# A change to a kernel

A Trainium2 kernel in raw Bass. Each change is traced through the code before it is run; then its result is given, and at the end why.

## The inputs

From the reference program:

~~~python
kernel_name = 'mk_adaln_ffn_d2_seqx_r4_870a35'
~~~

The reference program's inputs, by name, type and shape:

~~~text
x: float32 [4, 512, 512]
fside_BxSxS_0: float32 [4, 512, 512]
cond_512: float32 [4, 128]
L0_cond_w: float32 [512]
L0_cond_u: float32 [512]
L0_ffn_gate_w: float32 [16, 512]
L0_ffn_w1: float32 [16, 352, 512]
L0_ffn_w2: float32 [16, 512, 352]
L0_ffn_w3: float32 [16, 352, 512]
L0_ffn_sw1: float32 [704, 512]
L0_ffn_sw2: float32 [512, 704]
L0_ffn_sw3: float32 [704, 512]
L1_cond_w: float32 [512]
L1_cond_u: float32 [512]
L1_ffn_w1: float32 [2048, 512]
L1_ffn_b1: float32 [2048]
L1_ffn_ln_g: float32 [2048]
L1_ffn_ln_b: float32 [2048]
L1_ffn_w2: float32 [512, 2048]
L1_ffn_b2: float32 [512]
~~~

## The kernel

This version passes the check below. Parts that the changes do not touch are left out, as marked.

~~~python
from contextlib import ExitStack
import concourse.bass as bass
from concourse import mybir
P = 128
F32 = mybir.dt.float32
F32R = mybir.dt.float32r
BF16 = mybir.dt.bfloat16
I32 = mybir.dt.int32
ALU = mybir.AluOpType
ACT = mybir.ActivationFunctionType
AX_X = mybir.AxisListType.X
B, T, C = 4, 512, 512
CK = C // P
TT = T // P
NT = B * TT
# ... lines 16 to 20 left out
INNER = 2048
IK = INNER // P
# ... lines 23 to 25 left out
NPIECE = C * INNER // P // PIECE
ROUND = 12582912.0
EPS = 1e-5
def ds(i, n=1):
    return bass.ds(i, n)
def f32(ap):
    return ap.bitcast(F32)
def build(nc, xT, kT, x, cond, wu, gate, sw13, sw2, w13, w2, w1p, w2p, b1, lng, lnb, b2, out,
          xslots, yslots, yshared, upto=5):
    with ExitStack() as ctx:
# ... lines 36 to 49 left out
        def place(offset, tensors):
            got = []
            for name, shape, dt in tensors:
                got.append(at(name, shape, dt, offset))
                offset += size(shape, dt) + (-size(shape, dt) % 64)
            return got, offset
# ... lines 56 to 67 left out
        wscale = keep("wscale", [P, 2], F32)
# ... lines 69 to 73 left out
        Y = region(2 * C * 4)
        assert top[0] <= nc.sbuf_usable_end, (top[0], nc.sbuf_usable_end)
        ratio = at("ratio", [P, NT, C], F32, Bx)
        (w1q, w2q), _ = place(W, [("w1q", [P, NPIECE, PIECE], BF16), ("w2q", [P, NPIECE, PIECE], BF16)])
        y_sb = at("y_sb", [P, 2, C], F32, Y)
        def wkv_buffers(tag, at_):
            bufs, _ = place(at_, [
# ... lines 81 to 95 left out
        with ExitStack() as st:
            s = Sems(st, "c")
            (cond_sb, ea, tf, dfac), _ = place(A, [
# ... lines 99 to 120 left out
            def _(act):
# ... lines 122 to 125 left out
                act.activation(ea[:], ea[:], ACT.Exp, scale=-1.0).then_inc(s["exp_w"], 1)
                act.wait_ge(s["cond_sum"], 1)
                act.activation(tf[:], ps_c[:, 0:B], ACT.Exp, scale=-1.0).then_inc(s["exp_s"], 1)
            @block.vector
            def _(dve):
                dve.wait_ge(s["exp_s"], 1)
                dve.tensor_scalar(tf[:], tf[:], 1.0, None, ALU.add).then_inc(s["tf"], 1)
# ... lines 133 to 135 left out
                dve.tensor_scalar(dfac[:], tf[:], 0.5, 0.5, ALU.mult, ALU.add).then_inc(s["tf"], 1)
                dve.tensor_scalar(ofac[:], tf[:], 0.2, 0.8, ALU.mult, ALU.add).then_inc(s["tf"], 1)
                dve.wait_ge(s["tf"], 3)
                dve.wait_ge(s["exp_w"], 2)
                for b in range(B):
                    dve.tensor_scalar(decay[:, :, b, :], ea[:], dfac[:, b:b + 1], None, ALU.mult).then_inc(s["decay"], 1)
        def wkv(layer, s, bufs):
            k_in, x_in, ev, uv, fw, bw, mixed = bufs
            with_x = layer == 0
            def load(sp, b, c, first):
# ... lines 146 to 149 left out
                sp.dma_start(k_in[:, p], kT[ds(b), c].rearrange("a p t -> p (a t)")).then_inc(s[f"k_in{p}"], 16)
                if with_x:
                    if not first:
                        sp.wait_ge(s["mixed_ready"], u - 1)
                    sp.dma_start(x_in[:, p], xT[ds(b), c].rearrange("a p t -> p (a t)")).then_inc(s[f"x_in{p}"], 16)
            def landed(b, c):
                return 16 * (2 * b + c // 2 + 1)
            def prep_dve(dve, b, c):
# ... lines 158 to 160 left out
                dve.tensor_scalar(uv[:, p, 1], k_in[:, p], wu_sb[:, 2 * layer + 1, c:c + 1], 30.0,
                                  ALU.add, ALU.min).then_inc(s["uk_clipped"], 1)
            def prep_act(act, b, c):
# ... lines 164 to 168 left out
                if with_x:
                    act.wait_ge(s[f"x_in{p}"], landed(b, c))
                    act.activation(x_in[:, p], x_in[:, p], ACT.Exp, scale=-1.0).then_inc(s["ex"], 1)
                    act.wait_ge(s["ex"], 2 * u + 1)
                    act.activation(x_in[:, p], x_in[:, p], ACT.Copy, bias=1.0).then_inc(s["ex"], 1)
            def prep_pool(pool, b, c):
                p, u = c % 2, CK * b + c
                pool.wait_ge(s["ek_ready"], u + 1)
                pool.tensor_tensor(ev[:, p, 0], ev[:, p, 1], k_in[:, p], ALU.mult).then_inc(s["ev_ready"], 1)
                pool.wait_ge(s["eu_ready"], u + 1)
                pool.tensor_tensor(uv[:, p, 0], uv[:, p, 1], k_in[:, p], ALU.mult).then_inc(s["uv_ready"], 1)
            def mix_dve(dve, b, c, first):
                p, u = c % 2, CK * b + c
                d = decay[:, layer, ds(b), c]
                steps = 8
# ... lines 184 to 186 left out
                for j in range(2):
                    dve.tensor_tensor_scan(fw[:, j], d.to_broadcast([P, T]), ev[:, p, j], 0.0,
                                           ALU.mult, ALU.add).then_inc(s["step"], 1)
                for j in range(2):
                    dve.tensor_tensor_scan(bw[:, j, ::-1], d.to_broadcast([P, T]), ev[:, p, j, ::-1], 0.0,
                                           ALU.mult, ALU.add).then_inc(s["step"], 1)
                dve.wait_ge(s["step"], steps * u + 4)
                dve.scalar_tensor_tensor(out=fw[:, :, 0:T - 1], in0=bw[:, :, 1:T], scalar=d, in1=fw[:, :, 0:T - 1],
                                         op0=ALU.mult, op1=ALU.add).then_inc(s["step"], 1)
                dve.wait_ge(s["uv_ready"], u + 1)
                dve.wait_ge(s["step"], steps * u + 5)
                dve.tensor_tensor(fw[:], fw[:], uv[:, p], ALU.add).then_inc(s["step"], 1)
                dve.wait_ge(s["step"], steps * u + 6)
                if with_x:
                    dve.wait_ge(s["ex"], 2 * u + 2)
                    dve.scalar_tensor_tensor(out=fw[:, 1], in0=fw[:, 1], scalar=1e-8, in1=x_in[:, p],
                                             op0=ALU.max, op1=ALU.mult).then_inc(s["step"], 1)
                else:
                    dve.tensor_scalar(fw[:, 1], fw[:, 1], 1e-8, None, ALU.max).then_inc(s["step"], 1)
                dve.wait_ge(s["step"], steps * u + 7)
                dve.reciprocal(fw[:, 1], fw[:, 1]).then_inc(s["step"], 1)
                dve.wait_ge(s["step"], steps * u + 8)
# ... lines 209 to 212 left out
                dve.scalar_tensor_tensor(out=mixed[:, p], in0=fw[:, 0], scalar=ofac[:, ds(b)], in1=fw[:, 1],
                                         op0=ALU.mult, op1=ALU.mult).then_inc(s["mixed_ready"], 1)
# ... lines 215 to 218 left out
        with ExitStack() as st:
# ... lines 220 to 223 left out
            (s13h, s13l, s2h, s2l), _ = place(A, [
                ("s13h", [P, 2, CK, SF], F32R), ("s13l", [P, 2, CK, SF], F32R),
                ("s2h", [P, SFT, C], F32R), ("s2l", [P, SFT, C], F32R)])
            (xh, xl), _ = place(Bx, [("xh", [P, 2, CK, T], F32R), ("xl", [P, 2, CK, T], F32R)])
            (hh, hl), _ = place(Ch, [("hh", [P, SFT, T], F32R), ("hl", [P, SFT, T], F32R)])
# ... lines 229 to 232 left out
            (th, hf), hend = place(hbase, [("th", [P, T], F32), ("hf", [P, T], F32)])
# ... lines 234 to 248 left out
            def _(sp):
# ... lines 250 to 260 left out
                def store(b, t):
                    y = TT * b + t
                    sp.wait_ge(s["y_evicted"], y + 1)
                    sp.dma_start(yshared[ds(y)].rearrange("a p n -> p (a n)"), y_sb[:, t % 2]).then_inc(s[f"y_out{t % 2}"], 16)
# ... lines 265 to 277 left out
            def _(pool):
                def x_lo(b, c):
                    u = CK * b + c
                    pool.wait_ge(s["x_hi"], u + 1)
                    pool.tensor_tensor(xl[:, ds(b % 2), c].rearrange("p a t -> p (a t)"), mixed[:, c % 2],
                                       f32(xh[:, ds(b % 2), c].rearrange("p a t -> p (a t)")), ALU.subtract).then_inc(s["x_lo"], 1)
# ... lines 284 to 310 left out
            def _(act):
                def x_hi(b, c, first):
# ... lines 313 to 316 left out
                    act.activation(xh[:, ds(b % 2), c].rearrange("p a t -> p (a t)"), mixed[:, c % 2], ACT.Copy).then_inc(s["x_hi"], 1)
                    act.wait_ge(s["turned"], u + 1)
                    act.activation(tok[:, ds(TT * b, TT), c * P:(c + 1) * P], ps_t[:], ACT.Copy).then_inc(s["tok_ready"], 1)
                def hidden(b, f, first):
# ... lines 321 to 323 left out
                    act.activation(th[0:r], ps_u[0:r, f % 2, 0], ACT.Tanh, scale=0.5).then_inc(s["tanh"], 1)
# ... lines 325 to 327 left out
                    act.activation(hh[0:r, f], hf[0:r], ACT.Copy).then_inc(s["h_hi"], 1)
                def evict(b, t, first):
# ... lines 330 to 333 left out
                    act.activation(y_sb[:, t % 2], ps_y[:, t % 2], ACT.Copy).then_inc(s["y_evicted"], 1)
                prep_act(act, 0, 0)
                for c in range(CK):
                    if c + 1 < CK:
                        prep_act(act, 0, c + 1)
                    for n in range(cut[c], cut[c + 1]):
                        _, hi, _, rows, cols = pieces[n]
                        act.wait_ge(s[f"piece_in{n % 4}"], 16 * (n // 4 + 1))
                        act.activation(hi, stage[0:rows, n % 4, 0:cols], ACT.Copy).then_inc(s["piece_hi"], 1)
# ... lines 343 to 363 left out
            def _(dve):
                def hidden(b, f, first):
# ... lines 366 to 368 left out
                    dve.scalar_tensor_tensor(out=th[0:r], in0=th[0:r], scalar=1.0, in1=ps_u[0:r, f % 2, 0],
                                             op0=ALU.add, op1=ALU.mult).then_inc(s["silu"], 1)
# ... lines 371 to 373 left out
                    dve.scalar_tensor_tensor(out=hf[0:r], in0=th[0:r], scalar=0.5, in1=ps_u[0:r, f % 2, 1],
                                             op0=ALU.mult, op1=ALU.mult).then_inc(s["hidden"], 1)
                def logits(b):
                    dve.wait_ge(s["mixed_read"], CK * (b + 1))
                    dve.tensor_copy(probs[:, ds(TT * b, TT), :], ps_lg).then_inc(s["logits_read"], 1)
# ... lines 379 to 400 left out
            def _(pe):
# ... lines 402 to 417 left out
                def up(b, f, first):
# ... lines 419 to 424 left out
                    for w in range(2):
                        for c in range(CK):
                            hi, lo = s13h[:, w, c, f * P:f * P + r], s13l[:, w, c, f * P:f * P + r]
                            rh = xh[:, ds(b % 2), c].rearrange("p a t -> p (a t)")
                            rl = xl[:, ds(b % 2), c].rearrange("p a t -> p (a t)")
# ... lines 430 to 468 left out
        with ExitStack() as st:
# ... lines 470 to 473 left out
            (raw, shifted), _ = place(A + 40960, [
                ("raw", [P, 2, PIECE], F32), ("shifted", [P, 2, PIECE], F32)])
            tables, _ = place(Ch, [
# ... lines 477 to 511 left out
            def _(pool):
# ... lines 513 to 529 left out
                pool.wait_ge(s["wscale"], 1)
                for m in range(NW):
# ... lines 532 to 537 left out
                    pool.tensor_scalar(shifted[:, m % 2], raw[:, m % 2], winv[:, layer_w:layer_w + 1], -1.0,
                                       ALU.mult, ALU.max).then_inc(s["scaled"], 1)
                    pool.wait_ge(s["scaled"], m + 1)
                    pool.tensor_scalar(shifted[:, m % 2], shifted[:, m % 2], 1.0, ROUND,
                                       ALU.min, ALU.add).then_inc(s["rounded"], 1)
                pool.wait_ge(s["scattered"], 16 * NT * TOPK)
            @block.scalar
            def _(act):
                for m in range(NW):
                    act.wait_ge(s[f"raw_in{m % 2}"], 16 * (m // 2 + 1))
                    act.activation(shifted[:, m % 2], raw[:, m % 2], ACT.Abs,
                                   accum_out=abs_sum[:, m:m + 1]).then_inc(s["abs_summed"], 1)
# ... lines 550 to 553 left out
                for u in range(CK * B):
# ... lines 555 to 560 left out
                    act.activation(wq, shifted[:, m % 2], ACT.Copy, bias=-ROUND).then_inc(s["ternary"], 1)
                    act.wait_ge(s["turned"], u + 1)
                    act.activation(ratio[:, TT * b:TT * b + TT, c * P:(c + 1) * P], ps_t[:], ACT.Copy).then_inc(s["tok_ready"], 1)
# ... lines 564 to 584 left out
            def _(dve):
# ... lines 586 to 594 left out
                step(dve.tensor_reduce(top_[:], probs[:], AX_X, ALU.max))
# ... lines 596 to 598 left out
                step(dve.tensor_reduce(top_[:], probs[:], AX_X, ALU.add))
                step(dve.reciprocal(top_[:], top_[:]))
                step(dve.tensor_tensor(probs[:], probs[:], over_experts(top_[:]), ALU.mult))
                dve.wait_ge(s["tables"], 5)
                for k in range(TOPK):
                    step(dve.tensor_reduce(weight[:, k], probs[:], AX_X, ALU.max))
                    step(dve.tensor_tensor(cand[:], probs[:], over_experts(weight[:, k]), ALU.is_equal))
                    step(dve.tensor_tensor(cand[:], cand[:], over_tiles(index16[:]), ALU.mult))
                    step(dve.tensor_reduce(top_[:], cand[:], AX_X, ALU.min))
                    step(dve.tensor_tensor(chosen[:, k], over_tiles(index16[:]), over_experts(top_[:]), ALU.is_equal))
                    if k == 0:
                        step(dve.scalar_tensor_tensor(out=probs[:], in0=chosen[:, k], scalar=-2.0, in1=probs[:],
                                                      op0=ALU.mult, op1=ALU.add))
                dve.tensor_tensor(mask[:], chosen[:, 0], chosen[:, 1], ALU.add).then_inc(s["mask"], 1)
# ... lines 613 to 616 left out
                step(dve.tensor_reduce(blocks[:], many[:], AX_X, ALU.add))
                step(dve.tensor_tensor_scan(ends[:], ones[:, 0:E], blocks[:], 0.0, ALU.mult, ALU.add))
                step(dve.tensor_tensor(first_[:], ends[:], blocks[:], ALU.subtract))
                step(dve.tensor_scalar(first_[:], first_[:], float(P), None, ALU.mult))
                step(dve.tensor_tensor(rank[:], ps_r[:], over_tiles(first_[:]), ALU.add))
                for k in range(TOPK):
                    step(dve.tensor_tensor(cand[:], chosen[:, k], rank[:], ALU.mult))
                    step(dve.tensor_reduce(slotf[:, k], cand[:], AX_X, ALU.add))
# ... lines 625 to 627 left out
                step(dve.tensor_reduce(owner[:], past[:], AX_X, ALU.add))
                step(dve.tensor_scalar(block_expert[:], owner[:], float(E - 1), None, ALU.min))
                dve.wait_ge(s["abs_total"], 1)
                step(dve.tensor_reduce(wtotal[:], ps_w[:, 0:NW].rearrange("p (l n) -> p l n", l=2), AX_X, ALU.add))
                step(dve.tensor_scalar(wscale[:], wtotal[:], 1.0 / (C * INNER), 1e-5, ALU.mult, ALU.max))
                dve.reciprocal(winv[:], wscale[:]).then_inc(s["wscale"], 1)
# ... lines 634 to 639 left out
        with ExitStack() as st:
            s = Sems(st, "e")
            NU, ND = CK, FT
            (wuh, wul, wdh, wdl), end = place(A, [
                ("wuh", [P, 2, CK, 2 * F], F32R), ("wul", [P, 2, CK, 2 * F], F32R),
                ("wdh", [P, 2, FT, C], F32R), ("wdl", [P, 2, FT, C], F32R)])
            (rawu, rawd, rows_in, hid, gatev), end = place(Ch, [
# ... lines 647 to 649 left out
            (ah, al, bh, bl), _ = place(D, [
# ... lines 651 to 669 left out
            def _(sp):
                def body(i, p, one_before, two_before):
                    if two_before:
                        sp.wait_ge(s["x_turned"], i - 1)
                    sp.dma_start(rows_in[:, p], xslots[ds(i * P, P)]).then_inc(s[f"rows_in{p}"], 16)
                    e = sp.value_load(block_expert[0:1, ds(i)], min_val=0, max_val=E - 1)
                    for j in range(NU):
                        if one_before:
                            sp.wait_ge(s["wu_lo"], NU * (i - 1) + j + 1)
                        sp.dma_start(rawu[:, j], w13[ds(e), j].rearrange("a p n -> p (a n)")).then_inc(s[f"wu_in{j}"], 16)
                    for j in range(ND):
                        if one_before:
                            sp.wait_ge(s["wd_lo"], ND * (i - 1) + j + 1)
                        sp.dma_start(rawd[0:rows(j), j], w2[ds(e), j * P:j * P + rows(j)].rearrange("a p n -> p (a n)")).then_inc(s[f"wd_in{j}"], 16)
# ... lines 684 to 692 left out
            def split_up_act(act, i, p, two_before):
                for j in range(NU):
# ... lines 695 to 697 left out
                    act.activation(wuh[:, p, j], rawu[:, j], ACT.Copy).then_inc(s["wu_hi"], 1)
            def split_down_act(act, i, p, two_before):
                for j in range(ND):
# ... lines 701 to 704 left out
                    act.activation(wdh[0:r, p, j], rawd[0:r, j], ACT.Copy).then_inc(s["wd_hi"], 1)
            @block.scalar
            def _(act):
                def a_hi(i, p, two_before):
# ... lines 709 to 711 left out
                    act.activation(ah[:, p], ps_x[:], ACT.Copy).then_inc(s["a_hi"], 1)
                def b_hi(i, first):
# ... lines 714 to 716 left out
                    act.activation(bh[:], ps_h[:, 0:FT], ACT.Copy).then_inc(s["b_hi"], 1)
                def evict(i, p, two_before):
# ... lines 719 to 721 left out
                    act.activation(y_sb[:, p], ps_o[:, p], ACT.Copy).then_inc(s["y_evicted"], 1)
                    act.wait_ge(s["y_evicted"], i + 1)
                    act.dma_start(yslots[ds(i * P, P)], y_sb[:, p]).then_inc(s[f"y_out{p}"], 16)
# ... lines 725 to 746 left out
            def _(dve):
                def a_lo(i, p):
                    dve.wait_ge(s["a_hi"], i + 1)
                    dve.tensor_tensor(al[:, p], ps_x[:], f32(ah[:, p]), ALU.subtract).then_inc(s["a_lo"], 1)
                def b_lo(i):
                    dve.wait_ge(s["b_hi"], i + 1)
                    dve.tensor_tensor(bl[:], ps_h[:, 0:FT], f32(bh[:]), ALU.subtract).then_inc(s["b_lo"], 1)
                def w_lo(i, p):
                    for j in range(NU):
                        dve.wait_ge(s["wu_hi"], NU * i + j + 1)
                        dve.tensor_tensor(wul[:, p, j], rawu[:, j], f32(wuh[:, p, j]), ALU.subtract).then_inc(s["wu_lo"], 1)
                def body(i, p, one_before, two_before):
                    last = type(i) is int and i == NBLK - 1
                    if one_before:
                        b_lo(i - 1)
                    if not last:
                        a_lo(i + 1, 1 - p)
                        w_lo(i + 1, 1 - p)
                    dve.wait_ge(s["silu"], i + 1)
                    if one_before:
                        dve.wait_ge(s["h_turned"], i)
                    dve.tensor_tensor(hid[:, 0:F], gatev[:], ps_3[:, 0:F], ALU.mult).then_inc(s["hidden"], 1)
                dve.memset(hid[:, F:FT * P], 0.0).then_inc(s["padded"], 1)
                a_lo(0, 0)
                w_lo(0, 0)
                every_block(dve, body)
                b_lo(NBLK - 1)
            @block.tensor
            def _(pe):
                def turn_x(i, p, first):
                    pe.wait_ge(s[f"rows_in{p}"], 8 * (i - p) + 16)
                    if not first:
                        pe.wait_ge(s["a_lo"], i)
                    for c in range(CK):
                        last = pe.transpose(ps_x[:, c], rows_in[:, p, c * P:(c + 1) * P], ident[:])
                    last.then_inc(s["x_turned"], 1)
                def turn_h(i, first):
                    pe.wait_ge(s["hidden"], i + 1)
                    if not first:
                        pe.wait_ge(s["b_lo"], i)
                    for f in range(FT):
                        last = pe.transpose(ps_h[:, f], hid[:, f * P:(f + 1) * P], ident[:])
                    last.then_inc(s["h_turned"], 1)
                def up(i, p):
                    pe.wait_ge(s["a_lo"], i + 1)
                    for c in range(CK):
                        pe.wait_ge(s["wu_lo"], NU * i + c + 1)
                        for w, ps in enumerate((ps_1, ps_3)):
                            hi, lo = wuh[:, p, c, w * F:(w + 1) * F], wul[:, p, c, w * F:(w + 1) * F]
                            for n, (l_, r_) in enumerate(((ah, hi), (ah, lo), (al, hi))):
                                last = pe.matmul(ps[:, 0:F], l_[:, p, c], r_, start=(c == 0 and n == 0),
                                                 stop=(c == CK - 1 and n == 2))
                    last.then_inc(s["up_done"], 1)
                def down(i, p, two_before):
                    pe.wait_ge(s["b_lo"], i + 1)
                    pe.wait_ge(s["wd_lo"], ND * (i + 1))
                    if two_before:
                        pe.wait_ge(s["y_evicted"], i - 1)
                    for f in range(FT):
                        r = rows(f)
                        for n, (l_, r_) in enumerate(((bh, wdh), (bh, wdl), (bl, wdh))):
                            last = pe.matmul(ps_o[:, p], l_[0:r, f], r_[0:r, p, f], start=(f == 0 and n == 0),
                                             stop=(f == FT - 1 and n == 2))
                    last.then_inc(s["down_done"], 1)
                def body(i, p, one_before, two_before):
                    if not (type(i) is int and i == NBLK - 1):
                        turn_x(i + 1, 1 - p, False)
                    if one_before:
                        turn_h(i - 1, type(i) is int and i == 1)
                    up(i, p)
                    if one_before:
                        down(i - 1, 1 - p, type(i) is not int or i >= 3)
                pe.wait_ge(s["padded"], 1)
                turn_x(0, 0, True)
                every_block(pe, body)
                turn_h(NBLK - 1, False)
                down(NBLK - 1, (NBLK - 1) % 2, True)
        if upto < 4:
            return
        def wait(eng, sem, value):
            if type(value) is not int or value > 0:
# ... lines 828 to 836 stand in the diff
                ("ya", [P, 2, C], F32), ("yb", [P, 2, C], F32), ("ysh", [P, 2, C], F32),
                ("xin", [P, 2, C], F32), ("sig", [P, 2, C], F32)])
            assert end <= D
            (square, inv, rstd1), _ = place(D, [("square", [P, C], F32), ("inv", [P, NT], F32), ("rstd1", [P, NT], F32)])
            block = st.enter_context(nc.Block())
            @block.sync
            def _(sp):
                for t in range(NT):
                    p = t % 2
                    wait(sp, s["summed"], 3 * (t - 1))
                    sp.dma_start(ysh[:, p], yshared[t]).then_inc(s[f"rows_in{p}"], 16)
                    sp.dma_start(xin[:, p], x[t]).then_inc(s[f"rows_in{p}"], 16)
            @block.gpsimd
            def _(pool):
                pool.memset(half[:], -0.5).then_inc(s["half"], 1)
                for t in range(NT):
                    p = t % 2
                    wait(pool, s["summed"], 3 * (t - 1))
                    for k, dst in enumerate((ya, yb)):
                        pool.indirect_dma_start(dst[:, p], None, yslots, bass.IndirectOffsetOnAxis(
                            ap=slot[:, k, t:t + 1], axis=0)).then_inc(s[f"gathered{p}"], 16)
                pool.wait_ge(s["mean_square"], 1)
                pool.wait_ge(s["half"], 1)
                pool.tensor_tensor(rstd1[:], ssq[:], half[:], ALU.pow).then_inc(s["rstd"], 1)
            @block.scalar
            def _(act):
                for t in range(NT):
                    p = t % 2
                    act.wait_ge(s["summed"], 3 * t + 3)
                    wait(act, s["mixed"], t - 1)
                    act.activation(sig[:, p], x1[:, t], ACT.Sigmoid).then_inc(s["sigmoid"], 1)
                    if t:
                        act.wait_ge(s["mixed"], t)
                        wait(act, s["squared"], t - 1)
                        act.activation(square[:], z1[:, t - 1], ACT.Square, accum_out=ssq[:, t - 1:t]).then_inc(s["squared"], 1)
                act.wait_ge(s["mixed"], NT)
                act.wait_ge(s["squared"], NT - 1)
                act.activation(square[:], z1[:, NT - 1], ACT.Square, accum_out=ssq[:, NT - 1:NT]).then_inc(s["squared"], 1)
            @block.vector
            def _(dve):
                def mix(t):
                    dve.wait_ge(s["sigmoid"], t + 1)
                    dve.tensor_tensor(z1[:, t], sig[:, t % 2], ratio[:, t], ALU.mult).then_inc(s["mixed"], 1)
                    dve.wait_ge(s["mixed"], t + 1)
                    dve.tensor_reduce(amax1[:, t:t + 1], z1[:, t], AX_X, ALU.max, apply_absolute_value=True).then_inc(s["amax"], 1)
                for t in range(NT):
                    p = t % 2
                    dve.wait_ge(s[f"rows_in{p}"], 32 * (t // 2 + 1))
                    dve.tensor_tensor(x1[:, t], xin[:, p], ysh[:, p], ALU.add).then_inc(s["summed"], 1)
                    dve.wait_ge(s[f"gathered{p}"], 32 * (t // 2 + 1))
                    for k, rows_ in enumerate((ya, yb)):
                        dve.wait_ge(s["summed"], 3 * t + 1 + k)
                        dve.scalar_tensor_tensor(out=x1[:, t], in0=rows_[:, p], scalar=weight[:, k, t:t + 1], in1=x1[:, t],
                                                 op0=ALU.mult, op1=ALU.add).then_inc(s["summed"], 1)
                    if t:
                        mix(t - 1)
                mix(NT - 1)
                dve.wait_ge(s["squared"], NT)
                dve.tensor_scalar(ssq[:], ssq[:], 1.0 / C, EPS, ALU.mult, ALU.add).then_inc(s["mean_square"], 1)
                dve.wait_ge(s["rstd"], 1)
                dve.wait_ge(s["amax"], NT)
                dve.tensor_tensor(amax1[:], amax1[:], rstd1[:], ALU.mult).then_inc(s["stat"], 1)
                dve.wait_ge(s["stat"], 1)
                dve.tensor_scalar(amax1[:], amax1[:], 1e-5, None, ALU.max).then_inc(s["stat"], 1)
                dve.wait_ge(s["stat"], 2)
                dve.tensor_scalar(alpha[:], amax1[:], wscale[:, 0:1], 1.0 / 127.0, ALU.mult, ALU.mult).then_inc(s["stat"], 1)
                dve.reciprocal(inv[:], amax1[:]).then_inc(s["stat"], 1)
                dve.wait_ge(s["stat"], 4)
                dve.scalar_tensor_tensor(out=quant1[:], in0=inv[:], scalar=127.0, in1=rstd1[:],
                                         op0=ALU.mult, op1=ALU.mult).then_inc(s["stat"], 1)
        if upto < 5:
            return
        with ExitStack() as st:
            s = Sems(st, "f")
            big, end = place(Bx, [
                ("b1_sb", [P, INNER], F32), ("lng_sb", [P, INNER], F32), ("lnb_sb", [P, INNER], F32),
                ("b2_sb", [P, C], F32), ("pre", [P, 2, INNER], F32), ("hid5", [P, 2, INNER], F32),
                ("moved", [P, INNER], F32), ("junk", [P, INNER], BF16), ("hq", [P, INNER], BF16),
                ("hqT", [P, IK, P], BF16), ("moved1", [P, C], F32), ("xq", [P, C], BF16),
                ("xqT", [P, 2, CK, P], BF16), ("out_sb", [P, 2, C], F32)])
# ... lines 917 to 923 stand in the diff
            ps_k = st.enter_context(nc.psum_tensor("ps_k", [P, 2, IK // 2, P], BF16))
            ps_z = st.enter_context(nc.psum_tensor("ps_z", [P, C], F32))
            block = st.enter_context(nc.Block())
            def there(t):
                return type(t) is not int or 0 <= t < NT
            def every_step(eng, step):
                for t in (-1, 0, 1):
                    step(t, t % 2)
                with eng.Fori(1, NT // 2 - 1) as j:
                    step(2 * j, 0)
                    step(2 * j + 1, 1)
                for t in (NT - 2, NT - 1, NT, NT + 1):
                    step(t, t % 2)
            @block.sync
            def _(sp):
                for dst, src, n in ((b1_sb, b1, INNER), (lng_sb, lng, INNER), (lnb_sb, lnb, INNER), (b2_sb, b2, C)):
                    sp.dma_start(dst[:], src.to_broadcast([P, n])).then_inc(s["rows_in"], 16)
                def step(t, p):
                    if there(t - 1):
                        sp.wait_ge(s["out_ready"], 2 * (t - 1) + 2)
                        sp.dma_start(out[ds(t - 1)].rearrange("a p n -> p (a n)"), out_sb[:, 1 - p]).then_inc(s[f"out{1 - p}"], 16)
                for t in range(1, 3):
                    step(t, t % 2)
                with sp.Fori(1, NT // 2) as j:
                    step(2 * j + 1, 1)
                    step(2 * j + 2, 0)
                for p in range(2):
# ... lines 951 to 981 stand in the diff
                    step(2 * j, 0)
                    step(2 * j + 1, 1)
            @block.scalar
            def _(act):
                def step(t, p):
                    if there(t + 1):
                        wait(act, s["xq"], t + 1)
                        act.activation(moved1[:], z1[:, ds(t + 1)].rearrange("p a n -> p (a n)"), ACT.Copy, bias=ROUND,
                                       scale=quant1[:, ds(t + 1)]).then_inc(s["moved1"], 1)
                    if there(t):
# ... lines 992 to 1009 stand in the diff
                        act.activation(hqT[:], ps_k[:].rearrange("p a k n -> p (a k) n"), ACT.Copy).then_inc(s["hqT"], 1)
                every_step(act, step)
            @block.vector
            def _(dve):
                def step(t, p):
                    if there(t):
                        dve.wait_ge(s["up_done"], t + 1)
                        wait(dve, s["gelu"], t - 1)
                        dve.scalar_tensor_tensor(out=pre[:, p], in0=ps_i[:], scalar=alpha[:, ds(t)], in1=b1_sb[:],
# ... lines 1019 to 1025 stand in the diff
                        dve.scalar_tensor_tensor(out=pre[:, p], in0=hid5[:, p], scalar=1.0, in1=pre[:, p],
                                                 op0=ALU.add, op1=ALU.mult).then_inc(s["silu2"], 1)
# ... lines 1028 to 1037 stand in the diff
                        dve.tensor_scalar(xq[:], moved1[:], ROUND, None, ALU.subtract).then_inc(s["xq"], 1)
                        dve.wait_ge(s["x_turned"], t + 2)
                        wait(dve, s["up_done"], t)
                        dve.tensor_copy(xqT[:, 1 - p], ps_q[:]).then_inc(s["xqT"], 1)
                    if there(t - 1):
                        dve.wait_ge(s["moved"], t)
                        wait(dve, s["h_turned"], t - 1)
                        dve.tensor_scalar(hq[:], moved[:], ROUND, None, ALU.subtract).then_inc(s["hq"], 1)
                    if there(t - 2):
# ... lines 1047 to 1053 stand in the diff
                        dve.tensor_tensor(out_sb[:, p], out_sb[:, p], b2_sb[:], ALU.add).then_inc(s["out_ready"], 1)
                dve.wait_ge(s["rows_in"], 64)
                every_step(dve, step)
            @block.tensor
            def _(pe):
                def step(t, p):
                    if there(t + 1):
                        pe.wait_ge(s["xq"], t + 2)
                        wait(pe, s["xqT"], t + 1)
                        for c in range(CK):
                            last = pe.transpose(ps_q[:, c], xq[:, c * P:(c + 1) * P], ident_b[:])
                        last.then_inc(s["x_turned"], 1)
                        pe.wait_ge(s["xqT"], t + 2)
                        wait(pe, s["pre"], t + 1)
                        for n in range(INNER // C):
                            for c in range(CK):
                                last = pe.matmul(ps_i[:, n * C:(n + 1) * C], xqT[:, 1 - p, c],
                                                 w1q[:, 2 * c + n // 2, (n % 2) * C:(n % 2 + 1) * C], start=c == 0, stop=c == CK - 1)
                        last.then_inc(s["up_done"], 1)
                    if there(t - 1):
                        pe.wait_ge(s["hq"], t)
                        wait(pe, s["hqT"], t - 1)
                        for k in range(IK):
                            last = pe.transpose(ps_k[:, k // 8, k % 8], hq[:, k * P:(k + 1) * P], ident_b[:])
                        last.then_inc(s["h_turned"], 1)
                        pe.wait_ge(s["hqT"], t)
                        wait(pe, s["out_ready"], 2 * (t - 2) + 1)
                        for k in range(IK):
                            last = pe.matmul(ps_z[:], hqT[:, k], w2q[:, k // 2, (k % 2) * C:(k % 2 + 1) * C],
                                             start=k == 0, stop=k == IK - 1)
                        last.then_inc(s["down_done"], 1)
                every_step(pe, step)
def laid_out(inputs):
    import numpy as np
    def a(name):
        return np.asarray(inputs[name])
    def by_channel(v):
        return v.reshape(B, T, CK, P).transpose(0, 2, 3, 1)
    def column(v):
        return v.reshape(CK, P).T
    def up_weights(w1, w3):
        return np.concatenate([w1, w3], axis=-2).swapaxes(-1, -2).reshape(*w1.shape[:-2], CK, P, -1)
    arrays = {
        "xT": by_channel(a("x")),
        "kT": by_channel(a("fside_BxSxS_0")),
        "x": a("x").reshape(NT, P, C),
        "cond": a("cond_512").T,
        "wu": np.stack([column(a(n)) for n in ("L0_cond_w", "L0_cond_u", "L1_cond_w", "L1_cond_u")], axis=1),
        "gate": a("L0_ffn_gate_w").T.reshape(CK, P, E).transpose(1, 0, 2),
        "sw13": np.stack([a("L0_ffn_sw1").T.reshape(CK, P, SF), a("L0_ffn_sw3").T.reshape(CK, P, SF)]),
        "sw2": a("L0_ffn_sw2").T,
        "w13": up_weights(a("L0_ffn_w1"), a("L0_ffn_w3")),
        "w2": a("L0_ffn_w2").swapaxes(1, 2),
        "w1p": a("L1_ffn_w1").T.reshape(CK, P, 2, PIECE).transpose(0, 2, 1, 3).reshape(NPIECE, P, PIECE),
        "w2p": a("L1_ffn_w2").T.reshape(NPIECE, 2, P, C).transpose(0, 2, 1, 3).reshape(NPIECE, P, PIECE),
        "b1": a("L1_ffn_b1").reshape(1, INNER),
        "lng": a("L1_ffn_ln_g").reshape(1, INNER),
        "lnb": a("L1_ffn_ln_b").reshape(1, INNER),
        "b2": a("L1_ffn_b2").reshape(1, C),
    }
    return {n: np.ascontiguousarray(v) for n, v in arrays.items()}
def kernel(**inputs):
    import concourse.bacc as bacc
    from concourse.bass_utils import run_bass_kernel_spmd
    nc = bacc.Bacc("TRN2", target_bir_lowering=False, num_devices=1)
    arrays = laid_out(inputs)
    args = [nc.dram_tensor(n, v.shape, F32, kind="ExternalInput").ap() for n, v in arrays.items()]
    args.append(nc.dram_tensor("out", (NT, P, C), F32, kind="ExternalOutput").ap())
    args.append(nc.dram_tensor("xslots", (SLOTS, C), F32, kind="Internal").ap())
    args.append(nc.dram_tensor("yslots", (SLOTS, C), F32, kind="Internal").ap())
    args.append(nc.dram_tensor("yshared", (NT, P, C), F32, kind="Internal").ap())
    build(nc, *args)
    got = run_bass_kernel_spmd(nc, [arrays], core_ids=[0])
    return got.results[0]["out"].reshape(B, T, C)
~~~

## The check

Each version is built for the chip and then run in the instruction-level simulator with its race detector on. The run must end, and the outputs must be finite and agree with the reference within bounds. A version can fail by a data race, a semaphore race, a deadlock, NaN or inf, wrong values, a read of memory that it has not written, or a refusal by the build. The simulator fills memory that was never written with NaN and refuses most reads of bytes that still belong to an earlier tile.

## Change 1, to the kernel above

~~~diff
--- before.py
+++ after.py
@@ -828,9 +828,10 @@
                 eng.wait_ge(sem, value)
         (x1, z1), end = place(A, [("x1", [P, NT, C], F32), ("z1", [P, NT, C], F32)])
         assert end <= Bx
-        (alpha, quant1, ssq, amax1, half, minus1), _ = place(Y, [
+        (alpha, quant1, ssq, amax1, half, minus1, consts), _ = place(Y, [
             ("alpha", [P, NT], F32), ("quant1", [P, NT], F32), ("ssq", [P, NT], F32),
-            ("amax1", [P, NT], F32), ("half", [P, NT], F32), ("minus1", [P, NT], F32)])
+            ("amax1", [P, NT], F32), ("half", [P, NT], F32), ("minus1", [P, NT], F32),
+            ("consts", [P, 6], F32)])
         with ExitStack() as st:
             s = Sems(st, "g")
             (ya, yb, ysh, xin, sig), end = place(Ch, [
@@ -917,7 +918,7 @@
             b1_sb, lng_sb, lnb_sb, b2_sb, pre, hid5, moved, junk, hq, hqT, moved1, xq, xqT, out_sb = big
             assert end <= W, (end, W)
             (gsum, negmu, vsum, rstd, hsum, r2, amax2, m2, inv2, quant2, beta), end = place(W + 32768, [
-                (n, [P, NT], F32) for n in ("gsum", "negmu", "vsum", "rstd", "hsum", "r2", "amax2", "m2", "inv2",
+                (n, [P, 2], F32) for n in ("gsum", "negmu", "vsum", "rstd", "hsum", "r2", "amax2", "m2", "inv2",
                                             "quant2", "beta")])
             ps_q = st.enter_context(nc.psum_tensor("ps_q", [P, CK, P], BF16))
             ps_i = st.enter_context(nc.psum_tensor("ps_i", [P, INNER], F32))
@@ -951,31 +952,45 @@
                     sp.wait_ge(s[f"out{p}"], 16 * NT // 2)
             @block.gpsimd
             def _(pool):
-                def col(v, t):
-                    return v[:, ds(t)]
+                def tiny(out_, a, b, op, name):
+                    pool.tensor_tensor(out_, a, b, op).then_inc(s[name], 1)
+                def const(n):
+                    return consts[:, n:n + 1]
                 def step(t, p):
-                    if there(t):
-                        pool.wait_ge(s["gelu"], t + 1)
-                        pool.tensor_scalar(col(negmu, t), col(gsum, t), -1.0 / INNER, None, ALU.mult).then_inc(s["negmu"], 1)
-                        pool.wait_ge(s["var"], t + 1)
-                        pool.tensor_scalar(col(vsum, t), col(vsum, t), 1.0 / INNER, EPS, ALU.mult, ALU.add).then_inc(s["tiny"], 1)
-                        pool.wait_ge(s["tiny"], 5 * t + 1)
-                        pool.tensor_tensor(col(rstd, t), col(vsum, t), half[:, 0:1], ALU.pow).then_inc(s["rstd"], 1)
-                    if there(t):
-                        pool.wait_ge(s["hsq"], t + 1)
-                        pool.tensor_scalar(col(hsum, t), col(hsum, t), 1.0 / INNER, EPS, ALU.mult, ALU.add).then_inc(s["tiny"], 1)
-                        pool.wait_ge(s["tiny"], 5 * t + 2)
-                        pool.tensor_tensor(col(r2, t), col(hsum, t), half[:, 0:1], ALU.pow).then_inc(s["tiny"], 1)
-                        pool.wait_ge(s["tiny"], 5 * t + 3)
-                        pool.wait_ge(s["amax"], t + 1)
-                        pool.tensor_scalar(col(m2, t), col(amax2, t), col(r2, t), 1e-5, ALU.mult, ALU.max).then_inc(s["tiny"], 1)
-                        pool.wait_ge(s["tiny"], 5 * t + 4)
-                        pool.tensor_tensor(col(inv2, t), col(m2, t), minus1[:, 0:1], ALU.pow).then_inc(s["tiny"], 1)
-                        pool.tensor_scalar(col(beta, t), col(m2, t), wscale[:, 1:2], 1.0 / 127.0, ALU.mult, ALU.mult).then_inc(s["beta"], 1)
-                        pool.wait_ge(s["tiny"], 5 * t + 5)
-                        pool.tensor_scalar(col(quant2, t), col(r2, t), col(inv2, t), 127.0, ALU.mult, ALU.mult).then_inc(s["quant2"], 1)
-                pool.memset(minus1[:], -1.0).then_inc(s["minus1"], 1)
-                pool.wait_ge(s["minus1"], 1)
+                    def col(v):
+                        return v[:, p:p + 1]
+                    steps = 8
+                    pool.wait_ge(s["gelu"], t + 1)
+                    tiny(col(negmu), col(gsum), const(0), ALU.mult, "negmu")
+                    pool.wait_ge(s["var"], t + 1)
+                    tiny(col(vsum), col(vsum), const(1), ALU.mult, "tiny")
+                    pool.wait_ge(s["tiny"], steps * t + 1)
+                    tiny(col(vsum), col(vsum), const(2), ALU.add, "tiny")
+                    pool.wait_ge(s["tiny"], steps * t + 2)
+                    tiny(col(rstd), col(vsum), half[:, 0:1], ALU.pow, "rstd")
+                    pool.wait_ge(s["hsq"], t + 1)
+                    tiny(col(hsum), col(hsum), const(1), ALU.mult, "tiny")
+                    pool.wait_ge(s["tiny"], steps * t + 3)
+                    tiny(col(hsum), col(hsum), const(2), ALU.add, "tiny")
+                    pool.wait_ge(s["tiny"], steps * t + 4)
+                    tiny(col(r2), col(hsum), half[:, 0:1], ALU.pow, "tiny")
+                    pool.wait_ge(s["tiny"], steps * t + 5)
+                    pool.wait_ge(s["amax"], t + 1)
+                    tiny(col(m2), col(amax2), col(r2), ALU.mult, "tiny")
+                    pool.wait_ge(s["tiny"], steps * t + 6)
+                    tiny(col(m2), col(m2), const(3), ALU.max, "tiny")
+                    pool.wait_ge(s["tiny"], steps * t + 7)
+                    tiny(col(inv2), col(m2), minus1[:, 0:1], ALU.pow, "tiny")
+                    tiny(col(beta), col(m2), const(4), ALU.mult, "beta")
+                    pool.wait_ge(s["tiny"], steps * t + 8)
+                    tiny(col(inv2), col(inv2), const(5), ALU.mult, "inv2")
+                    pool.wait_ge(s["inv2"], t + 1)
+                    tiny(col(quant2), col(r2), col(inv2), ALU.mult, "quant2")
+                pool.memset(minus1[:], -1.0).then_inc(s["consts"], 1)
+                for n, value in ((0, -1.0 / INNER), (1, 1.0 / INNER), (2, EPS), (3, 1e-5), (5, 127.0)):
+                    pool.memset(const(n), value).then_inc(s["consts"], 1)
+                pool.tensor_scalar(const(4), wscale[:, 1:2], 1.0 / 127.0, None, ALU.mult).then_inc(s["consts"], 1)
+                pool.wait_ge(s["consts"], 7)
                 for t in (0, 1):
                     step(t, t % 2)
                 with pool.Fori(1, NT // 2) as j:
@@ -992,18 +1007,18 @@
                         act.wait_ge(s["pre"], t + 1)
                         act.activation(hid5[:, p], pre[:, p], ACT.Tanh, scale=0.5).then_inc(s["tanh"], 1)
                         act.wait_ge(s["silu2"], t + 1)
-                        act.activation(hid5[:, p], pre[:, p], ACT.Gelu, scale=0.5, accum_out=gsum[:, ds(t)]).then_inc(s["gelu"], 1)
+                        act.activation(hid5[:, p], pre[:, p], ACT.Gelu, scale=0.5, accum_out=gsum[:, p:p + 1]).then_inc(s["gelu"], 1)
                     if there(t - 1):
                         act.wait_ge(s["normed"], t)
                         act.wait_ge(s["var"], t)
-                        act.activation(junk[:], hid5[:, 1 - p], ACT.Square, accum_out=hsum[:, ds(t - 1)]).then_inc(s["hsq"], 1)
+                        act.activation(junk[:], hid5[:, 1 - p], ACT.Square, accum_out=hsum[:, 1 - p:2 - p]).then_inc(s["hsq"], 1)
                         act.wait_ge(s["quant2"], t)
                         wait(act, s["hq"], t - 1)
-                        act.activation(moved[:], hid5[:, 1 - p], ACT.Copy, bias=ROUND, scale=quant2[:, ds(t - 1)]).then_inc(s["moved"], 1)
+                        act.activation(moved[:], hid5[:, 1 - p], ACT.Copy, bias=ROUND, scale=quant2[:, 1 - p:2 - p]).then_inc(s["moved"], 1)
                     if there(t):
                         act.wait_ge(s["negmu"], t + 1)
                         wait(act, s["hsq"], t)
-                        act.activation(junk[:], hid5[:, p], ACT.Square, bias=negmu[:, ds(t)], accum_out=vsum[:, ds(t)]).then_inc(s["var"], 1)
+                        act.activation(junk[:], hid5[:, p], ACT.Square, bias=negmu[:, p:p + 1], accum_out=vsum[:, p:p + 1]).then_inc(s["var"], 1)
                     if there(t - 1):
                         act.wait_ge(s["h_turned"], t)
                         wait(act, s["down_done"], t - 1)
@@ -1019,7 +1034,7 @@
                                                  op0=ALU.mult, op1=ALU.add).then_inc(s["pre"], 1)
                     if there(t - 1):
                         dve.wait_ge(s["var"], t)
-                        dve.scalar_tensor_tensor(out=hid5[:, 1 - p], in0=hid5[:, 1 - p], scalar=negmu[:, ds(t - 1)], in1=lng_sb[:],
+                        dve.scalar_tensor_tensor(out=hid5[:, 1 - p], in0=hid5[:, 1 - p], scalar=negmu[:, 1 - p:2 - p], in1=lng_sb[:],
                                                  op0=ALU.add, op1=ALU.mult).then_inc(s["centred"], 1)
                     if there(t):
                         dve.wait_ge(s["tanh"], t + 1)
@@ -1028,10 +1043,10 @@
                     if there(t - 1):
                         dve.wait_ge(s["rstd"], t)
                         dve.wait_ge(s["centred"], t)
-                        dve.scalar_tensor_tensor(out=hid5[:, 1 - p], in0=hid5[:, 1 - p], scalar=rstd[:, ds(t - 1)], in1=lnb_sb[:],
+                        dve.scalar_tensor_tensor(out=hid5[:, 1 - p], in0=hid5[:, 1 - p], scalar=rstd[:, 1 - p:2 - p], in1=lnb_sb[:],
                                                  op0=ALU.mult, op1=ALU.add).then_inc(s["normed"], 1)
                         dve.wait_ge(s["normed"], t)
-                        dve.tensor_reduce(amax2[:, ds(t - 1)], hid5[:, 1 - p], AX_X, ALU.max, apply_absolute_value=True).then_inc(s["amax"], 1)
+                        dve.tensor_reduce(amax2[:, 1 - p:2 - p], hid5[:, 1 - p], AX_X, ALU.max, apply_absolute_value=True).then_inc(s["amax"], 1)
                     if there(t + 1):
                         dve.wait_ge(s["moved1"], t + 2)
                         wait(dve, s["x_turned"], t + 1)
@@ -1047,7 +1062,7 @@
                         dve.wait_ge(s["down_done"], t - 1)
                         wait(dve, s[f"out{p}"], 8 * (t - 2 - p))
                         dve.wait_ge(s["beta"], t - 1)
-                        dve.scalar_tensor_tensor(out=out_sb[:, p], in0=ps_z[:], scalar=beta[:, ds(t - 2)],
+                        dve.scalar_tensor_tensor(out=out_sb[:, p], in0=ps_z[:], scalar=beta[:, p:p + 1],
                                                  in1=x1[:, ds(t - 2)].rearrange("p a n -> p (a n)"),
                                                  op0=ALU.mult, op1=ALU.add).then_inc(s["out_ready"], 1)
                         dve.wait_ge(s["out_ready"], 2 * (t - 2) + 1)
~~~

### Trace

1. The hunks, in order.
 - Placement at `Y`: adds `consts` [P, 6] F32 after `minus1`.
 - Placement at `W + 32768`: eleven statistics shrink from [P, NT] to [P, 2].
 - Pool body: fused `tensor_scalar` steps become `tensor_tensor` with constant columns; `tiny` rises from 5 to 8 increments per step; semaphores `inv2` and `consts` are new and `minus1` is gone; the `there(t)` guards go.
 - ACT: `gsum`, `negmu` and `vsum` use column p; `hsum` and `quant2` use column 1-p.
 - DVE: `negmu`, `rstd` and `amax2` use column 1-p; `beta` uses column p.

2. Space. `Y` is `region(2 * C * 4)`, 4096 bytes. Six [P, 16] F32 tensors take 64 bytes each, 384 in all, and `consts` adds 24 bytes. It fits. At `W + 32768` a [P, 2] tensor of 8 bytes is padded to 64 by `place`, so the offsets stay as before. `w1q` and `w2q` hold 8192 BF16 elements each per partition, 32768 bytes together, and end where the statistics start.

3. Are the constants written before use? `minus1` gives one increment, the five memsets (columns 0, 1, 2, 3, 5) give five, and `const(4)` gives one: seven, matching `pool.wait_ge(s["consts"], 7)`. Column 4 is the only one outside the memset list, and the `tensor_scalar` writes it. It reads `wscale[:, 1:2]`, written by DVE in the quantising block before `wscale` was signalled, under its own `keep` allocation. `half` is written by `pool.memset(half[:], -0.5)` in the block of `Sems(st, "g")`, and pool waits for it there. `const(n)` indices 0 to 5 fit the width of 6.

4. Does the `tiny` count hold? In order: vsum mult 1, vsum add 2, hsum mult 3, hsum add 4, r2 pow 5, m2 mult 6, m2 max 7, inv2 pow 8. That is 8, equal to `steps = 8`.
 - t=0: waits are 1 before vsum add, 2 before rstd, 3 before hsum add, 4 before r2, 5 before m2 mult, 6 before m2 max, 7 before inv2 and beta, 8 before inv2 times 127.
 - t=7: 57 to 64. t=15: 121 to 128, the final total.
 - Each wait needs every increment issued so far, so no later increment can stand in for one. The second inv2 write signals `inv2`, and `pool.wait_ge(s["inv2"], t + 1)` precedes quant2. Every read of a value Pool has just written therefore has a wait. The Trainium skill's GPSIMD page says consecutive Pool instructions are not a barrier between cores; these waits meet that warning.

5. Are the operands legal? All are [P, 1] F32 in SBUF on Pool, with no PSUM. The `pow` form of `tensor_tensor` was already used here. Both inputs and the output have one column.

6. Does the arithmetic match? negmu is gsum·(-1/INNER). vsum is vsum/INNER+EPS. m2 is max(amax2·r2, 1e-5). beta is m2·(wscale/127). quant2 is r2·(inv2·127). Only the rounding order changes, by fp32 last bits. A quantised element sitting on a tie could move by one level, a small effect on one term of a 2048-term sum.

7. Is the column parity right? In ACT step t'=5, p=1: gelu(5) writes column 1, and hsq(4) and moved(4) use 1-p=0. In DVE step 6, p=0: normed(5) uses column 1, out(4) uses `beta[:, p:p + 1]`, column 0. Pool step 5 has p=1. For t=-1, p is 1 and no statistic of index -1 is touched. The last, t=17, p=1, reads beta(15) in column 1. Pool runs only t=0, 1 and then 2j, 2j+1, up to 15, so dropping `there(t)` removes nothing.

8. Now reuse: index t+2 overwrites the column of index t. First `gsum`. Can gelu(2) overwrite it while Pool reads gsum(0)? ACT step 0 holds `act.wait_ge(s["negmu"], t + 1)`, negmu ≥ 1, before var(0), and Pool's negmu instruction is the reader. Closed.

9. `negmu`: Pool writes negmu(2) after gelu ≥ 3. Its readers are var(0) on ACT and centred(0) on DVE. ACT step 1 waits normed ≥ 1 and var ≥ 1 before gelu(2) can issue, and DVE waits centred ≥ 1 before normed(0). Both readers are complete.

10. `vsum` and `rstd`: var(2) overwrites vsum(0), last read by the pow of rstd(0). ACT passed normed ≥ 1 in step 1, and normed(0) waited rstd ≥ 1. Closed. Pool's rstd(2) follows var ≥ 3, itself after normed ≥ 1, so the DVE read of rstd(0) is finished.

11. `hsum`, `r2`, `inv2`: hsq(2) is in ACT step 3. ACT step 1 waited quant2 ≥ 1, and quant2(0) follows all waits on tiny 1 to 8 and on inv2. r2(2) needs hsq ≥ 3, so quant2(0), which reads r2 and inv2, is complete before they are overwritten.

12. `amax2` and `m2`: amax(2) is in DVE step 3. DVE step 2 waited beta ≥ 1 ahead of out(0), and beta(0) came after tiny ≥ 7, so the m2 product has read amax2(0). m2(2) waits amax ≥ 3, issued after that beta wait, so beta(0)'s read of m2 is done; inv2(0)'s read is covered by tiny ≥ 8.

13. `beta` lives longest, being read two steps later. Can Pool write beta(2) before out(0) reads column 0? beta(2) needs amax ≥ 3. amax(2) is issued in DVE step 3, after step 2, where out(0) signals `out_ready` and DVE then runs `dve.wait_ge(s["out_ready"], 2 * (t - 2) + 1)`, value 1. The read is complete, not merely issued. At t=14 the same chain gives out(12) complete at out_ready ≥ 25 before amax(14) in step 15.

14. `quant2`: Pool writes quant2(2) after hsq ≥ 3, in ACT step 3. moved(0) read column 0 in ACT step 1. Later in that step ACT waits h_turned ≥ 1, PE waited hq ≥ 1, and DVE waited moved ≥ 1 before hq(0). The read is complete.

15. Could the new code stall? No cross-engine wait was added, and negmu, rstd, beta, quant2 are produced in the same order after the same inputs. The extra waits are on Pool's own earlier instructions. No wait on the removed `minus1` semaphore remains in the printed block. The `Sems` class is left out, so how a new name gets its semaphore is not visible; the net growth is one.

16. Weighing: counts, parity, constants and every two-slot reuse close. The riskiest new access is Pool's beta(t+2) over beta(t), closed by the `out_ready` wait in DVE step t+2 ahead of the amax that beta(t+2) needs. What remains is the slight rounding change and the unseen semaphore helper. The forecast is a pass.

Verdict before the run: it passes the check (chance of passing: 93 in 100).

### Result

The version was refused by the build.

~~~text
AssertionError: tensor_tensor on nc.gpsimd: max with in0 dt.float32, in1 dt.float32 and out dt.float32 has no Pool-engine datapath: with a floating-point out the Pool engine runs only pow, or add, subtract and mult on floating-point inputs (neuron-cc: NCC_IBIR766 "the Pool engine only supports pow/add/subtract/mult for float TensorTensor", or NCC_IXCG966 / NCC_IXCG083 when in0 is a 32- or 64-bit integer); use nc.vector.tensor_tensor
  line 953, in build: @block.gpsimd
  line 995, in _: step(t, t % 2)
  line 981, in step: tiny(col(m2), col(m2), const(3), ALU.max, "tiny")
  line 956, in tiny: pool.tensor_tensor(out_, a, b, op).then_inc(s[name], 1)
~~~

## Trying a fix

The message refuses a Pool `tensor_tensor` whose op is max and whose in0, in1 and out are all float32: for a floating-point output Pool runs only pow, add, subtract and mult in that form. Lines 995 and 981 lead from `step(t, t % 2)` to `tiny(col(m2), col(m2), const(3), ALU.max, "tiny")`; line 956 is the helper's `pool.tensor_tensor`. Change 1 split the fused `tensor_scalar` with `ALU.mult, ALU.max` and sent its clamp through that helper. The other eleven `tiny` calls use mult, add or pow, so no other printed call has the slip. The repair can keep the clamp and its one `tiny` increment in a form that Pool accepts. `tensor_scalar`, already used on Pool with max, does so in place, without a trip to DVE and back.

~~~diff
--- before.py
+++ after.py
@@ -979,5 +979,5 @@
                     tiny(col(m2), col(amax2), col(r2), ALU.mult, "tiny")
                     pool.wait_ge(s["tiny"], steps * t + 6)
-                    tiny(col(m2), col(m2), const(3), ALU.max, "tiny")
+                    pool.tensor_scalar(col(m2), col(m2), const(3), None, ALU.max).then_inc(s["tiny"], 1)
                     pool.wait_ge(s["tiny"], steps * t + 7)
                     tiny(col(inv2), col(m2), minus1[:, 0:1], ALU.pow, "tiny")
~~~

The clamp becomes a Pool `tensor_scalar` with a [P, 1] float32 scalar, a form that the passing kernel used with `ALU.mult, ALU.max`. It still sends the seventh of eight `tiny` increments, so waits, constants and column reuse are unchanged. The new points are max as the first and only op, and any later fault that the early refusal hid, such as a reuse of the two-column statistics. Those chains appear closed, so a pass is likely. Chance of passing: 91 in 100.

The patched version passed the check.

The run confirms that Pool's `tensor_scalar` takes max here and that the counts and column reuse pass; the patched version was not run on a chip. The text before the run says "The other eleven `tiny` calls"; the step makes thirteen, so twelve others use mult, add or pow. The patch cures the fault and adds no wait. It gives up the `tensor_tensor` form for this one clamp. A place on DVE would be possible, at the price of new waits between the engines.

## Why change 1 failed

The rule comes from the build's message: on Pool, a `tensor_tensor` with a floating-point output takes a short list of operations, and `max` is not on it. Before the change the clamp was the second operation of `pool.tensor_scalar(col(m2, t), col(amax2, t), col(r2, t), 1e-5, ALU.mult, ALU.max)`, an instruction form to which that limit does not apply.

On a chip. The build refuses this version, so no program exists and nothing reaches a chip.

The trace in hindsight. Step 5 went wrong. It checked memory space, dtype and shape, then wrote "The `pow` form of `tensor_tensor` was already used here", letting one accepted operation vouch for all four that `tiny` receives. Step 4 even listed "m2 max 7" without asking whether that operation is legal in that form.

In the printed kernel, Pool `tensor_tensor` carries only `ALU.mult`, `ALU.subtract` and `ALU.pow`, while Pool `max` and `min` appear only in `tensor_scalar`. `ALU.add` was new in that form too, and it proved legal. The contrast marks the calls that needed proof, though it does not state the rule.

The counts of eight `tiny` and seven `consts` increments in steps 3 and 4 hold, and the patched version passed with the column reuse of steps 8 to 14. Step 16 named `beta` reuse as the riskiest access; its order does close, but the risk lay in the operation.

To carry over. When fused `tensor_scalar` steps on Pool are split into `tensor_tensor` calls, check every operation in the new form against what Pool accepts there: with a float output, only pow, add, subtract and mult, so a `max` must stay in another form or go to the Vector engine.
